# A change to a kernel

A Trainium2 kernel in raw Bass. Each change is traced through the code before it is run; then its result is given, and at the end why.

## The inputs

From the reference program:

~~~python
kernel_name = 'mk_lm_tower_d1_tok_ids512_r4_d8cc5d'
~~~

The reference program's inputs, by name, type and shape:

~~~text
x: int32 [32, 256]
L0_tok_emb_table: float32 [125, 128]
L0_tok_conv_w: float32 [128, 4, 2]
L0_attn_Wq: float32 [128, 128]
L0_attn_Wk: float32 [128, 128]
L0_attn_Wv: float32 [128, 128]
L0_attn_rel_pos_bias: float32 [1, 8, 127]
L0_ffn_gate_weight: float32 [16, 128]
L0_ffn_w1: float32 [16, 512, 128]
L0_ffn_w2: float32 [16, 128, 512]
~~~

## The kernel

This version passes the check below. Parts that the changes do not touch are left out, as marked.

~~~python
from contextlib import ExitStack
import concourse.bass as bass
from concourse import mybir
F32 = mybir.dt.float32
BF16 = mybir.dt.bfloat16
I32 = mybir.dt.int32
U32 = mybir.dt.uint32
ALU = mybir.AluOpType
ACT = mybir.ActivationFunctionType
AX = mybir.AxisListType
P = 128
BATCH, T, D = 32, 256, 128
NT = T // P
TILES = BATCH * NT
H, HD = 8, 16
VW = 32
VOCAB, CONTEXT, GROUP = 125, 2, 4
WINDOW = 64
NREL = 2 * WINDOW - 1
BIASW = NT * P + P
E, F = 16, 512
TOP_K = 2
CAP = BATCH * T + P
ZERO_ROW = E * CAP
BLOCKS = -(-(BATCH * T * TOP_K // P + E - 1) // 8) * 8
ZERO_PARTS = 16
UNROLL = 8
AHEAD = 2
EPS = 1e-5
TURNS = BLOCKS // UNROLL
assert TURNS - 2 == E
LOW = -3.0e38
TERMS = [(0, 0), (0, 1), (1, 0), (1, 1), (0, 2), (2, 0)]
KROWS = len(TERMS) * HD
POOL_CONSTANTS, DVE_CONSTANTS = 23, 16
IDENT_MADE, GROUPS_MADE = 7, 9
FIRST_STEP, LAST_STEP = -5, BATCH + 2
BIAS_STEP = -2
LOOP_FROM, LOOP_TO = 4, 24
def settled(eng, passed, b):
    if not isinstance(b.n, int):
        eng.sem_inc(passed, 1)
class Batch:
    def __init__(self, quad, off, in_loop):
        self.n = off + 4 * quad
        self.par = off % 2
        self.quarter = off % 4
        self.half = off // 2 + 2 * quad
        self.live = in_loop or 0 <= off < BATCH
def run_steps(eng, step):
    for s in range(FIRST_STEP, LOOP_FROM):
        step(lambda d: Batch(0, s + d, False))
    with eng.Fori(LOOP_FROM // 4, LOOP_TO // 4) as quad:
        for u in range(4):
            step(lambda d: Batch(quad, u + d, True))
    for s in range(LOOP_TO, LAST_STEP + 1):
        step(lambda d: Batch(0, s + d, False))
def run_turns(eng, turn):
    turn(0)
    with eng.Fori(1, TURNS - 1) as i:
        turn(i)
    turn(TURNS - 1)
def wait(eng, semaphore, count):
    if not isinstance(count, int) or count > 0:
        eng.wait_ge(semaphore, count)
def tower_kernel(nc, x, emb, conv_w, wq, wk, wv, rel_bias, gate_w, w1, w2, out):
    with ExitStack() as ctx:
        def sb(name, shape, dt=F32):
            return ctx.enter_context(nc.sbuf_tensor(name, shape, dt))
        def pb(name, shape=(P, 512), dt=F32):
            return ctx.enter_context(nc.psum_tensor(name, list(shape), dt))
        def sem(name):
            return ctx.enter_context(nc.semaphore(name))
        expert_rows = nc.dram_tensor("expert_rows", (ZERO_ROW + P, D), F32)
        bias_rows = nc.dram_tensor("bias_rows", (H, 512), F32)
# ... lines 76 to 80 left out
        earlier = sb("earlier", [P, P], BF16)
# ... lines 82 to 146 left out
        before = [sb(f"before{i}", [P, NT, E], BF16) for i in range(2)]
# ... lines 148 to 187 left out
        bank_a, bank_b, bank_c = pb("bank_a"), pb("bank_b"), pb("bank_c")
# ... lines 189 to 207 left out
        S = {n: sem(n) for n in names}
# ... lines 209 to 212 left out
        stacked = [sem(f"stacked{i}") for i in range(2)]
        STAT, LN2, RSTD2, ROUTE, COUNT, SLOT = 4, 4, 2, 8, 2, 4
        SP, PE, DVE = mybir.EngineType.SP, mybir.EngineType.PE, mybir.EngineType.DVE
        def plan_values(engine, at, largest_value):
            values = []
            for half in range(UNROLL // 4):
                _, four = nc.values_load_multi_w_load_instructions(
                    plan_i[0:1, bass.ds(at + 4 * half, 4)], engines=[engine], min_val=0, max_val=largest_value,
                    skip_runtime_bounds_check_because="the plan is made on the chip from counts and cut to this range")
                values += list(four)
            return values
        def zero_ends(eng, engine, half):
            for quad in range(2):
                first = E // 2 * half + 4 * quad
                _, ends = nc.values_load_multi_w_load_instructions(
                    end_i[0:1, first:first + 4], engines=[engine], min_val=0, max_val=ZERO_ROW - P,
                    skip_runtime_bounds_check_because="a region's start and a count of at most every token")
                for end in ends:
                    eng.dma_start(expert_rows[bass.ds(end, P), :], zeros[:, :]).then_inc(S["padded"], 16)
        def zero_sums(eng, first, last):
            eng.wait_ge(S["turned_mm"], H * BATCH)
            for i in range(first, last):
                part = sums[:, i * (E * F // ZERO_PARTS):(i + 1) * (E * F // ZERO_PARTS)]
                if eng is nc.vector:
                    ins = eng.memset(part, 0.0)
                else:
                    ins = eng.copy(part.rearrange("p (a b) -> p a b", b=P),
                                   zeros[:, :].unsqueeze(1).broadcast_to([P, E * F // ZERO_PARTS // P, P]))
                ins.then_inc(S["sums_zero"], 1)
        def route_logits(v, b):
            if b.live:
                v.wait_ge(S["logit_mm"], b.n + 1)
                v.tensor_copy(logits[:, :, :].rearrange("p t e -> p (t e)"), logit_ps).then_inc(S["route_dve"], 1)
        def route_largest(v, b):
            if b.live:
                v.wait_ge(S["route_dve"], ROUTE * b.n + 1)
                settled(v, S["vector_passed"], b)
                for t in range(NT):
                    v.max(largest[:, t, :], logits[:, t, :]).then_inc(S["route_dve"], 1)
        def route_index(v, b):
            if b.live:
                v.wait_ge(S["route_dve"], ROUTE * b.n + 1 + NT)
                settled(v, S["vector_passed"], b)
                for t in range(NT):
                    v.max_index(largest_at[:, t, :], largest[:, t, :], logits[:, t, :]).then_inc(S["route_dve"], 1)
        def route_choice(v, b):
            if b.live:
                v.wait_ge(S["route_dve"], ROUTE * b.n + 1 + 2 * NT)
                wait(v, S["chosen_kept"], b.n - 1)
                wait(v, S["slot_dve"], SLOT * b.n - SLOT)
                for k in range(TOP_K):
                    at = largest_at[:, :, k:k + 1].broadcast_to([P, NT, E])
                    ex = expert_f[:, :].unsqueeze(1).broadcast_to([P, NT, E])
                    v.tensor_tensor(chosen[b.par][:, k, :, :], ex, at, ALU.is_equal).then_inc(S["route_dve"], 1)
                v.tensor_tensor(gap_all[:, bass.ds(NT * b.n, NT)].unsqueeze(2), largest[:, :, 1:2],
                                largest[:, :, 0:1], ALU.subtract).then_inc(S["gap_done"], 1)
        def route_mask(v, b):
            if b.live:
                v.wait_ge(S["route_dve"], ROUTE * b.n + 1 + 2 * NT + TOP_K)
                v.wait_ge(S["gap_done"], b.n + 1)
                wait(v, S["rank_mm"], b.n - 1)
                wait(v, S["count_dve"], COUNT * b.n - COUNT)
                v.tensor_tensor(mask[b.par][:, :, :], chosen[b.par][:, 0, :, :], chosen[b.par][:, 1, :, :],
                                ALU.add).then_inc(S["route_dve"], 1)
        def route_count(v, b, tile):
            if b.live:
                cur, nxt, m = before[b.par], before[1 - b.par], mask[b.par]
                if tile == 0:
                    v.wait_ge(S["route_dve"], ROUTE * b.n + ROUTE)
                    wait(v, S["count_dve"], COUNT * b.n)
                    v.tensor_tensor(cur[:, 1, :], cur[:, 0, :], m[:, 0, :], ALU.add).then_inc(S["count_dve"], 1)
                else:
                    v.wait_ge(S["count_dve"], COUNT * b.n + 1)
                    wait(v, S["rank_mm"], b.n)
                    v.tensor_tensor(nxt[:, 0, :], cur[:, 1, :], m[:, 1, :], ALU.add).then_inc(S["count_dve"], 1)
        def place(v, b, stage):
            if not b.live:
                return
            if stage == 0:
                v.wait_ge(S["rank_mm"], b.n + 1)
                wait(v, S["slot_dve"], SLOT * b.n)
                v.tensor_tensor(slot[:, :, :], rank_ps.rearrange("p (t e) -> p t e", e=E),
                                region[:, :].unsqueeze(1).broadcast_to([P, NT, E]), ALU.add).then_inc(
                    S["slot_dve"], 1)
            if stage == 1:
                v.wait_ge(S["slot_dve"], SLOT * b.n + 1)
                v.tensor_tensor(slot_of[:, :, :, :], chosen[b.par][:, :, :, :],
                                slot[:, :, :].unsqueeze(1).broadcast_to([P, TOP_K, NT, E]), ALU.mult).then_inc(
                    S["slot_dve"], 1)
            if stage == 2:
                v.wait_ge(S["slot_dve"], SLOT * b.n + 2)
                v.tensor_reduce(slot_f[:, :], slot_of[:, :, :, :].rearrange("p k t e -> p (k t) e"), AX.X,
                                ALU.add).then_inc(S["slot_dve"], 1)
            if stage == 3:
                v.wait_ge(S["slot_dve"], SLOT * b.n + 3)
                wait(v, scattered[b.par], 16 * TOP_K * NT * b.half)
                v.tensor_copy(slot_i[b.par][:, :], slot_f[:, :]).then_inc(S["slot_dve"], 1)
        def finish_sync(sp):
            sp.wait_ge(S["plan_done"], 1)
# ... lines 312 to 314 left out
            for i in range(2):
                sp.wait_ge(scattered[i], 16 * TOP_K * TILES // 2)
            sp.wait_ge(S["val_mm"], 2 * BATCH)
            sp.wait_ge(S["plan_done"], 2)
            def load(turn):
                if not isinstance(turn, int):
                    sp.wait_ge(S["gates_done"], 1)
                    sp.dma_start(w2_nat[:, bass.ds(turn + -1, 1), :],
                                 w2[bass.ds(turn + -1, 1), :, :].rearrange("e d f -> d e f")).then_inc(S["w2_in"], 16)
                rows = plan_values(SP, UNROLL * turn, ZERO_ROW)
                for u, row in enumerate(rows):
                    wait(sp, S["block_turned"], UNROLL * turn + u - UNROLL + 1)
                    sp.dma_start(block_rows[u], expert_rows[bass.ds(row, P), :]).then_inc(block_in[u], 16)
# ... lines 328 to 333 left out
        def finish_scalar(act):
            act.wait_ge(S["gap_done"], BATCH)
            act.activation(gap_exp[:, :], gap_all[:, :], ACT.Exp).then_inc(S["gap_exp_done"], 1)
            act.wait_ge(S["plan_done"], 1)
            zero_ends(act, mybir.EngineType.Activation, 1)
            def copy_rows(k, u):
                act.wait_ge(S["block_turned"], k + 1)
                act.copy(blockT[u % 4], turn_ps[u % 4]).then_inc(S["blockT_done"], 1)
            def silu(k, u):
                act.wait_ge(S["up_mm"], k + 1)
                wait(act, S["summed"], k - 1)
                act.activation(hidden[u % 2], up_ps[u % 4][:, :], ACT.Silu).then_inc(S["silu_done"], 1)
            for u in range(AHEAD):
                copy_rows(u, u)
            def turn_of_blocks(turn):
                for u in range(UNROLL):
                    if not isinstance(turn, int) or turn < TURNS - 1 or u < UNROLL - AHEAD:
                        copy_rows(UNROLL * turn + u + AHEAD, u + AHEAD)
                    silu(UNROLL * turn + u, u)
# ... lines 353 to 357 left out
        def finish_vector(v):
            done = 0
            def link(ins):
                nonlocal done
                done += 1
                ins.then_inc(S["plan_dve"], 1)
                v.wait_ge(S["plan_dve"], done)
# ... lines 365 to 388 left out
            v.wait_ge(S["gap_exp_done"], 1)
            v.wait_ge(S["chosen_kept"], BATCH)
            v.wait_ge(S["val_mm"], 2 * BATCH)
            link(v.tensor_scalar(gap_exp1[:, :], gap_exp[:, :], 1.0, None, ALU.add))
            link(v.reciprocal(share[:, 0, :], gap_exp1[:, :]))
# ... lines 394 to 401 left out
            def add_hidden(turn):
                places = plan_values(DVE, 2 * P + UNROLL * turn, (E - 1) * F)
                for u, at in enumerate(places):
                    v.wait_ge(S["silu_done"], UNROLL * turn + u + 1)
                    wait(v, S["summed"], UNROLL * turn + u)
                    here = sums[:, bass.ds(at, F)]
                    v.tensor_tensor(here, here, hidden[u % 2], ALU.add).then_inc(S["summed"], 1)
# ... lines 409 to 428 left out
        def finish_tensor(pe):
            pe.wait_ge(S["count_dve"], COUNT * BATCH)
            pe.wait_ge(S["slot_dve"], SLOT * BATCH)
            pe.matmul(bank_c[:, 0:E], onesb[:, :], before[BATCH % 2][:, 0, :], start=True, stop=True).then_inc(
                S["count_mm"], 1)
# ... lines 434 to 436 left out
            mm.then_inc(S["plan_mm"], 1)
            pe.wait_ge(S["v_done"], BATCH)
            pe.wait_ge(S["w1_done"], BATCH)
            pe.wait_ge(S["o_norm_done"], BATCH)
            pe.wait_ge(S["oT_done"], BATCH)
            pe.wait_ge(S["plan_done"], 2)
            pe.wait_ge(S["exp_done"], H * BATCH)
            def turn_rows(turn, u):
                pe.wait_ge(block_in[u], 16 * turn + 16)
                pe.transpose(turn_ps[u % 4], block_rows[u], ident[:, :]).then_inc(S["block_turned"], 1)
            def products(turn):
                for u, at in enumerate(plan_values(PE, 2 * P + UNROLL * turn, (E - 1) * F)):
                    k = UNROLL * turn + u
                    if u < UNROLL - AHEAD:
                        turn_rows(turn, u + AHEAD)
                    elif not isinstance(turn, int) or turn < TURNS - 1:
                        turn_rows(turn + 1, u + AHEAD - UNROLL)
                    pe.wait_ge(S["blockT_done"], k + 1)
                    wait(pe, S["silu_done"], k - 3)
                    pe.matmul(up_ps[u % 4][:, :], blockT[u % 4], w1T[:, bass.ds(at, F)], start=True,
                              stop=True).then_inc(S["up_mm"], 1)
# ... lines 458 to 483 left out
        def _(sp):
# ... lines 485 to 489 left out
            def shift_bias():
                sp.wait_ge(S["bias_row"], 3)
                sp.dma_start(bias_rows[:, :], bias_ext[:, :]).then_inc(S["bias_in"], 16)
                sp.wait_ge(S["bias_in"], 16)
                shifted = bass.AP(bias_rows, 0, [[1, P], [512, H], [1, BIASW]])
                sp.dma_start(probs[:, :, 0:BIASW], shifted).then_inc(S["bias_wide"], 16)
            def step(at):
                if isinstance(at(0).n, int) and at(0).n == BIAS_STEP - 1:
                    shift_bias()
                b = at(5)
                if b.live:
                    wait(sp, S["onehot_done"], b.n - 1)
                    row = x[bass.ds(b.n, 1), :]
                    sp.dma_start(tok[b.par][:, :], row.partition_broadcast(P)).then_inc(tok_in[b.par], 16)
                    wait(sp, S["w1_mm"], b.n - 1)
                    rows = w1.rearrange("e f d -> (e f) d")[bass.ds(b.n * 2 * P, 2 * P), :]
                    sp.dma_start(w1_in[b.par][:, :, :], rows.rearrange("(t p) d -> p t d", p=P)).then_inc(
                        w1_loaded[b.par], 16)
                b = at(3)
                if b.live:
                    sp.wait_ge(S["split_pool"], b.n + 1)
                    sp.wait_ge(S["part2_done"], b.n + 1)
                    wait(sp, S["scores_mm"], H * b.n - H)
                    for i, (pq, pk) in enumerate(TERMS):
                        for side, part in ((0, pq), (1, pk)):
                            sp.dma_start(stack[b.par][i * HD:(i + 1) * HD, side, :, :],
                                         qk_part[b.par][:, side, part, :]).then_inc(stacked[b.par], 16)
            run_steps(sp, step)
            finish_sync(sp)
        @block.gpsimd
        def _(g):
            done = 0
            def tick(ins):
                nonlocal done
                done += 1
                ins.then_inc(S["const_pool"], 1)
            def made():
                g.wait_ge(S["const_pool"], done)
# ... lines 528 to 567 left out
            def step(at):
                b = at(-3)
                if b.live:
                    g.wait_ge(S["slot_dve"], SLOT * b.n + SLOT)
                    for k in range(TOP_K):
                        for t in range(NT):
# ... lines 574 to 586 left out
                        S["rstd_pool"], 1)
                b = at(3)
                if b.live:
                    g.wait_ge(S["rest_done"], b.n + 1)
                    g.wait_ge(S["part2_done"], b.n + 1)
                    part = qk_part[b.par]
                    g.tensor_tensor(part[:, :, 2, :], qk_rest[b.par][:, :, :], part[:, :, 1, :],
                                    ALU.subtract).then_inc(S["split_pool"], 1)
                b = at(-2)
                if b.live:
                    g.wait_ge(S["route_dve"], ROUTE * b.n + ROUTE)
                    keep = chosen_all[:, :, bass.ds(NT * b.n, NT), :]
                    settled(g, S["pool_passed"], b)
                    g.tensor_copy(keep, chosen[b.par][:, :, :, :]).then_inc(S["chosen_kept"], 1)
                b = at(1)
                if b.live:
                    g.wait_ge(S["scored_dve"], NT * H * b.n + NT * H)
                    wait(g, S["max_mm"], b.n - 1)
                    m, parts = row_max[b.par], max_parts[b.par]
                    settled(g, S["pool_passed"], b)
                    g.tensor_copy(parts[:, :, 0:H], m[:, :, :]).then_inc(S["max_split"], 1)
                    g.wait_ge(S["max_split"], 2 * b.n + 1)
                    g.tensor_tensor(parts[:, :, H:2 * H], m[:, :, :], parts[:, :, 0:H], ALU.subtract).then_inc(
                        S["max_split"], 1)
                b = at(-1)
                if b.live:
# ... lines 613 to 620 left out
        def _(act):
# ... lines 622 to 624 left out
            def step(at):
                def bias_piece(i):
                    if isinstance(at(0).n, int) and at(0).n == BIAS_STEP:
                        act.wait_ge(S["bias_ps"], i + 1)
                        act.copy(bias_flat[:, i * 512:(i + 1) * 512], bias_banks[i][:, :]).then_inc(
                            S["bias_done"], 1)
                def exp(b, h):
                    if b.live:
                        act.wait_ge(S["turned_mm"], H * b.n + h + 1)
                        wait(act, S["val_mm"], 2 * b.n - 1 + h // 4)
                        act.activation(probs[:, h, :], ps_turn[h % 2][:, :], ACT.Exp).then_inc(S["exp_done"], 1)
                exp(at(-1), 6)
                exp(at(-1), 7)
                b = at(0)
                if b.live:
                    act.wait_ge(S["max_mm"], b.n + 1)
                    wait(act, S["turned_mm"], H * b.n - H)
                    act.copy(maxT[b.par][0:2 * H, :], max_ps).then_inc(S["maxT_done"], 1)
                b = at(4)
                if b.live:
                    act.wait_ge(S["embed_mm"], b.n + 1)
                    if at(3).live:
                        act.wait_ge(S["xnT_mm"], at(3).n + 1)
                    h = hres[:, bass.ds(NT * b.n, NT), :].rearrange("p t d -> p (t d)")
                    act.activation(h, emb_ps, ACT.Relu).then_inc(S["relu_done"], 1)
                b = at(3)
                if b.live:
                    act.wait_ge(S["xnT_mm"], b.n + 1)
                    wait(act, S["v_mm"], b.n - 1)
                    act.copy(xnT[b.par][:, :], xnT_ps).then_inc(S["xnT_done"], 1)
                exp(at(0), 0)
                b = at(3)
                if b.live:
                    act.wait_ge(S["qk_mm"], b.n + 1)
                    wait(act, stacked[b.par], 32 * len(TERMS) * b.half)
                    act.copy(qk_part[b.par][:, :, 0, :], qk_ps.rearrange("p (s t) -> p s t", s=2)).then_inc(
                        S["part1_done"], 1)
                b = at(-2)
                if b.live:
                    act.wait_ge(S["xn2T_mm"], b.n + 1)
                    wait(act, S["logit_mm"], b.n)
                    act.copy(xn2T[:, :], xn2T_ps).then_inc(S["xn2T_done"], 1)
                b = at(-1)
                if b.live:
                    act.wait_ge(S["val_mm"], 2 * b.n + 2)
                    wait(act, S["o_mm"], b.n)
                    act.copy(oT[:, :], ps_val[:, :]).then_inc(S["oT_done"], 1)
                exp(at(0), 1)
                bias_piece(1)
                if isinstance(at(0).n, int) and at(0).n == BATCH:
                    zero_sums(act, 5, ZERO_PARTS)
                b = at(4)
                exp(at(0), 2)
                if b.live:
                    act.wait_ge(S["w1_mm"], b.n + 1)
                    act.copy(w1T[:, bass.ds(2 * P * b.n, 2 * P)], w1_ps).then_inc(S["w1_done"], 1)
                exp(at(0), 3)
                bias_piece(3)
                b = at(3)
                if b.live:
                    act.wait_ge(S["rest_done"], b.n + 1)
                    act.copy(qk_part[b.par][:, :, 1, :], qk_rest[b.par][:, :, :]).then_inc(S["part2_done"], 1)
                b = at(3)
                if b.live:
                    act.wait_ge(S["v_mm"], b.n + 1)
                    wait(act, S["val_mm"], 2 * b.n - 6)
                    act.copy(v_op[b.quarter][:, :, :, 0:HD],
                             v_ps.rearrange("p (t h d) -> p t h d", t=NT, d=HD)).then_inc(S["v_done"], 1)
                exp(at(0), 4)
                exp(at(0), 5)
# ... lines 695 to 698 left out
        def _(v):
# ... lines 700 to 717 left out
            for i in range(2):
                v.tensor_scalar(wqkT[:, i, :].rearrange("p (d h) -> p d h", h=H),
                                bank_a[:, i * P:(i + 1) * P].rearrange("p (h d) -> p d h", h=H),
                                HD ** -0.5 if i == 0 else 1.0, None, ALU.mult).then_inc(S["setup_dve"], 1)
            v.tensor_copy(wvT[:, :], bank_a[:, 2 * P:3 * P]).then_inc(S["setup_dve"], 1)
            v.tensor_copy(gateT[:, :], bank_a[:, 3 * P:3 * P + E]).then_inc(S["setup_dve"], 1)
# ... lines 724 to 740 left out
            def step(at):
                def bias_piece(i):
                    if isinstance(at(0).n, int) and at(0).n == BIAS_STEP:
                        v.wait_ge(S["bias_ps"], i + 1)
                        v.tensor_copy(bias_flat[:, i * 512:(i + 1) * 512], bias_banks[i][:, :]).then_inc(
                            S["bias_done"], 1)
                def score(h, t):
                    b = at(1)
                    if b.live:
                        if t == 0:
                            v.wait_ge(S["scores_mm"], H * b.n + h + 1)
                            wait(v, S["turned_mm"], H * b.n - 2 * H + h + 1)
                            if h == 0:
                                wait(v, S["max_split"], 2 * b.n - 2)
                            settled(v, S["vector_passed"], b)
                        u = P - P * t
                        v.tensor_tensor_reduce(scored[:, b.par, h, t * T:(t + 1) * T],
                                               ps_score[h % 2][:, t * T:(t + 1) * T], bias[:, h, u:u + T],
                                               1.0, LOW, ALU.add, ALU.max,
                                               row_max[b.par][:, t, h:h + 1]).then_inc(S["scored_dve"], 1)
                def tile_of(b, t):
                    return hres[:, bass.ds(NT * b.n + t, 1), :].rearrange("p t d -> p (t d)")
                if isinstance(at(1).n, int) and at(1).n == 0:
                    v.wait_ge(S["bias_done"], 6)
                score(0, 0)
                place(v, at(-3), 0)
                score(0, 1)
                b = at(4)
                if b.live:
                    v.wait_ge(tok_in[b.par], 16 * b.half + 16)
                    wait(v, S["embed_mm"], b.n - 1)
                    v.tensor_scalar(onehot[b.par][:, 1:1 + T], tok[b.par][:, :], float(VOCAB - 1), vocab_f[:, 0:1],
                                    ALU.min, ALU.is_equal).then_inc(S["onehot_done"], 1)
                place(v, at(-3), 1)
                b = at(-2)
                if b.live:
                    wait(v, S["xn2_done"], NT * b.n)
                    v.wait_ge(S["rstd2_pool"], RSTD2 * b.n + RSTD2)
                    wait(v, scattered[b.par], 16 * TOP_K * NT * b.half)
                    wait(v, S["xn2T_mm"], b.n - 1)
                    for t in range(NT):
                        v.tensor_scalar(xn2[b.par][:, t, :], tile_of(b, t), moments2[:, t, 0:1],
                                        rstd2[:, t:t + 1], ALU.subtract, ALU.mult).then_inc(S["xn2_done"], 1)
                score(1, 0)
                place(v, at(-3), 2)
# ... lines 786 to 789 left out
                b = at(3)
                if b.live:
                    v.wait_ge(S["part1_done"], b.n + 1)
                    wait(v, S["split_pool"], b.n - 1)
                    v.tensor_tensor(qk_rest[b.par][:, :, :], qk_ps.rearrange("p (s t) -> p s t", s=2),
                                    qk_part[b.par][:, :, 0, :], ALU.subtract).then_inc(S["rest_done"], 1)
                if isinstance(at(0).n, int) and at(0).n == BATCH + 1:
                    zero_sums(v, 0, 5)
                score(3, 0)
                b = at(4)
                if b.live:
                    v.wait_ge(S["relu_done"], b.n + 1)
                    wait(v, S["xn_done"], NT * b.n - NT)
                    settled(v, S["vector_passed"], b)
                    for t in range(NT):
                        v.bn_stats(stats[b.par][:, t, :], tile_of(b, t)).then_inc(S["stat_dve"], 1)
# ... lines 806 to 816 left out
                route_largest(v, at(-2))
                if b.live:
                    v.wait_ge(S["rstd_pool"], 2 * b.n + 2)
                    wait(v, S["xnT_mm"], b.n - 1)
                    for t in range(NT):
                        v.tensor_scalar(xn[b.par][:, t, :], tile_of(b, t), moments[b.par][:, t, 0:1],
                                        rstd[b.par][:, t:t + 1], ALU.subtract, ALU.mult).then_inc(S["xn_done"], 1)
                bias_piece(2)
                score(5, 1)
                route_index(v, at(-2))
                b = at(-1)
                if b.live:
                    v.wait_ge(S["o_mm"], b.n + 1)
                    o = o_ps.rearrange("p (c w) -> p c w", w=VW)
                    wait(v, S["o_norm_done"], b.n)
                    v.reciprocal(o_rec[:, :].unsqueeze(2), o[:, :, HD:HD + 1]).then_inc(S["o_chain"], 1)
                score(6, 0)
                route_choice(v, at(-2))
                if b.live:
                    v.wait_ge(S["o_chain"], b.n + 1)
                    wait(v, S["hres_done"], b.n)
                    v.tensor_tensor(o_norm[:, :, :].rearrange("p t (h d) -> p (t h) d", d=HD), o[:, :, 0:HD],
                                    o_rec[:, :].unsqueeze(2).broadcast_to([P, NT * H, HD]), ALU.mult).then_inc(
                        S["o_norm_done"], 1)
                score(6, 1)
                route_mask(v, at(-2))
                if b.live:
                    v.wait_ge(S["o_norm_done"], b.n + 1)
                    h = hres[:, bass.ds(NT * b.n, NT), :]
                    v.tensor_tensor(h, h, o_norm[:, :, :], ALU.add).then_inc(S["hres_done"], 1)
                bias_piece(4)
                score(7, 0)
                route_count(v, at(-2), 0)
                if b.live:
                    v.wait_ge(S["hres_done"], b.n + 1)
                    wait(v, S["xn2_done"], NT * b.n)
                    settled(v, S["vector_passed"], b)
                    for t in range(NT):
                        v.bn_stats(stats2[:, t, :], tile_of(b, t)).then_inc(S["ln2_dve"], 1)
# ... lines 856 to 865 left out
        def _(pe):
# ... lines 867 to 885 left out
            def step(at):
                def bias_piece(i):
                    if not isinstance(at(0).n, int) or at(0).n != BIAS_STEP:
                        return
                    pe.wait_ge(S["bias_wide"], 16)
                    pe.wait_ge(S["bias_row"], 3)
                    h, u = divmod(i * 512, BIASW)
                    done = 0
                    while done < 512:
                        n = min(BIASW - u, 512 - done)
                        mm = pe.matmul(bias_banks[i][:, done:done + n], anti[:, :], probs[:, h, u:u + n],
                                       start=True, stop=True)
                        done, u, h = done + n, 0, h + 1
                    mm.then_inc(S["bias_ps"], 1)
                def score(h):
                    b = at(1)
                    if b.live:
                        if h == 0:
                            pe.wait_ge(stacked[b.par], 32 * len(TERMS) * b.half + 32 * len(TERMS))
                        wait(pe, S["scored_dve"], NT * (H * b.n + h - 1))
                        st = stack[b.par]
                        for t in range(NT):
                            mm = pe.matmul(ps_score[h % 2][:, t * T:(t + 1) * T], st[:, 0, h, t * P:(t + 1) * P],
                                           st[:, 1, h, :], start=True, stop=True)
                        mm.then_inc(S["scores_mm"], 1)
                def turn(b, h):
                    if not b.live:
                        return
                    wait(pe, S["exp_done"], H * b.n + h - 1)
                    pe.wait_ge(S["scored_dve"], NT * (H * b.n + h + 1))
                    bank = ps_turn[h % 2]
                    for j in range(NT):
                        for t in range(NT):
# ... lines 919 to 921 left out
                    if h == 0:
                        pe.wait_ge(S["maxT_done"], b.n + 1)
                    pe.matmul(bank[:, :].rearrange("p (j t) -> p j t", j=NT), minus_sel[:, h, :],
                              maxT[b.par][:, :].unsqueeze(1).broadcast_to([P, NT, T]),
                              start=False, stop=True, skip_group_check=True).then_inc(S["turned_mm"], 1)
                def values(b, group):
                    if not b.live:
                        return
                    pe.wait_ge(S["exp_done"], H * b.n + 4 * group + 4)
                    pe.wait_ge(S["v_done"], b.n + 1)
                    if group == 0:
                        wait(pe, S["oT_done"], b.n)
                    for j in range(NT):
                        for q in range(4):
                            h = 4 * group + q
                            mm = pe.matmul(ps_val[VW * q:VW * (q + 1), group * T:(group + 1) * T],
                                           v_op[b.quarter][:, j, h, :], probs[:, h, j * T:(j + 1) * T],
                                           start=(j == 0), stop=(j == NT - 1))
                    mm.then_inc(S["val_mm"], 1)
                if isinstance(at(1).n, int) and at(1).n == 0:
                    pe.wait_ge(S["bias_done"], 6)
                score(0)
# ... lines 944 to 947 left out
                if b.live:
                    pe.wait_ge(S["max_split"], 2 * b.n + 2)
                    if at(-3).live:
                        wait(pe, S["slot_dve"], SLOT * at(-3).n + 1)
                    for t in range(NT):
                        mm = pe.transpose(max_ps[:, t * P:(t + 1) * P], max_parts[b.par][:, t, :], identb[:, :])
                    mm.then_inc(S["max_mm"], 1)
                b = at(4)
                if b.live:
                    pe.wait_ge(S["onehot_done"], b.n + 1)
                    wait(pe, S["v_done"], b.n - 1)
                    wait(pe, S["w1_done"], b.n)
                    for t in range(NT):
                        for k in range(CONTEXT):
                            mm = pe.matmul(emb_ps[:, t * D:(t + 1) * D],
                                           onehot[b.par][0:VOCAB, t * P + k:t * P + k + P], table[0:VOCAB, k, :],
                                           start=(k == 0), stop=(k == CONTEXT - 1))
                    mm.then_inc(S["embed_mm"], 1)
                b = at(3)
                if b.live:
                    pe.wait_ge(S["xn_done"], NT * b.n + NT)
                    wait(pe, S["v_done"], b.n)
                    pe.wait_ge(S["w1_done"], b.n + 1)
                    for t in range(NT):
                        mm = pe.transpose(xnT_ps[:, t * P:(t + 1) * P], xn[b.par][:, t, :], ident[:, :])
                    mm.then_inc(S["xnT_mm"], 1)
                bias_piece(0)
                score(2)
                turn(at(0), 0)
                b = at(3)
                if b.live:
                    pe.wait_ge(S["xnT_done"], b.n + 1)
                    prev = at(-2)
                    if prev.live:
                        pe.wait_ge(S["o_norm_done"], prev.n + 1)
                    for side in range(2):
                        mm = pe.matmul(qk_ps[:, side * T:(side + 1) * T], wqkT[:, side, :], xnT[b.par][:, :],
                                       start=True, stop=True)
                    mm.then_inc(S["qk_mm"], 1)
                b = at(-2)
                if b.live:
                    pe.wait_ge(S["xn2_done"], NT * b.n + NT)
                    if at(0).live:
                        pe.wait_ge(S["maxT_done"], at(0).n + 1)
                    elif at(-3).live:
                        pe.wait_ge(S["slot_dve"], SLOT * at(-3).n + 1)
                    for t in range(NT):
                        mm = pe.transpose(xn2T_ps[:, t * P:(t + 1) * P], xn2[b.par][:, t, :], ident[:, :])
                    mm.then_inc(S["xn2T_mm"], 1)
                bias_piece(1)
                values(at(-1), 1)
# ... lines 999 to 1001 left out
                if b.live:
                    pe.wait_ge(S["xn2T_done"], b.n + 1)
                    for t in range(NT):
                        mm = pe.matmul(logit_ps[:, t * E:(t + 1) * E], xn2T[:, t * P:(t + 1) * P], gateT[:, :],
                                       start=True, stop=True)
                    mm.then_inc(S["logit_mm"], 1)
                bias_piece(2)
                b = at(4)
                if b.live:
                    pe.wait_ge(w1_loaded[b.par], 16 * b.half + 16)
                    pe.wait_ge(S["relu_done"], b.n + 1)
                    prev = at(3)
                    if prev.live:
                        pe.wait_ge(S["xnT_done"], prev.n + 1)
                    for t in range(2):
                        mm = pe.transpose(w1_ps[:, t * P:(t + 1) * P], w1_in[b.par][:, t, :], ident[:, :])
                    mm.then_inc(S["w1_mm"], 1)
                score(4)
                turn(at(0), 2)
                bias_piece(3)
                b = at(-1)
                if b.live:
                    pe.wait_ge(S["oT_done"], b.n + 1)
                    other = at(3)
                    if other.live:
                        pe.wait_ge(S["part1_done"], other.n + 1)
                        pe.wait_ge(S["rest_done"], other.n + 1)
                    for t in range(NT):
                        for group in range(2):
                            c = t * 2 + group
                            mm = pe.transpose(o_ps[:, c * P:(c + 1) * P],
                                              oT[:, group * T + t * P:group * T + (t + 1) * P], ident[:, :])
                    mm.then_inc(S["o_mm"], 1)
                score(5)
                turn(at(0), 3)
                bias_piece(4)
                b = at(3)
                if b.live:
                    other = at(4)
                    if other.live:
                        pe.wait_ge(S["w1_done"], other.n + 1)
                    for t in range(NT):
                        mm = pe.matmul(v_ps[:, t * D:(t + 1) * D], xnT[b.par][:, t * P:(t + 1) * P], wvT[:, :],
                                       start=True, stop=True)
                    mm.then_inc(S["v_mm"], 1)
                score(6)
                turn(at(0), 4)
# ... lines 1049 to 1051 left out
                values(at(0), 0)
                b = at(-2)
                if b.live:
                    pe.wait_ge(S["route_dve"], ROUTE * b.n + ROUTE)
                    pe.wait_ge(S["count_dve"], COUNT * b.n + 1)
                    for t in range(NT):
                        pe.matmul(rank_ps[:, t * E:(t + 1) * E], earlier[:, :], mask[b.par][:, t, :],
                                  start=True, stop=False)
                        mm = pe.matmul(rank_ps[:, t * E:(t + 1) * E], onesb[:, :], before[b.par][:, t, :],
                                       start=False, stop=True)
                    mm.then_inc(S["rank_mm"], 1)
            run_steps(pe, step)
            finish_tensor(pe)
_INS = ["x", "L0_tok_emb_table", "L0_tok_conv_w", "L0_attn_Wq", "L0_attn_Wk", "L0_attn_Wv", "L0_attn_rel_pos_bias",
        "L0_ffn_gate_weight", "L0_ffn_w1", "L0_ffn_w2"]
def kernel(**inputs):
# ... lines 1068 to 1073 left out
    for name in _INS:
        a = _np.ascontiguousarray(inputs[name])
        arrays[f"in_{name}"] = a
        args.append(nc.dram_tensor(f"in_{name}", a.shape, _mybir.dt.from_np(a.dtype), kind="ExternalInput").ap())
    out = nc.dram_tensor("out_0", (BATCH, T, D), _mybir.dt.float32, kind="ExternalOutput").ap()
# ... lines 1079 to 1082 left out
~~~

## The check

Each version is built for the chip and then run in the instruction-level simulator with its race detector on. The run must end, and the outputs must be finite and agree with the reference within bounds. A version can fail by a data race, a semaphore race, a deadlock, NaN or inf, wrong values, a read of memory that it has not written, or a refusal by the build. The simulator fills memory that was never written with NaN and refuses most reads of bytes that still belong to an earlier tile. The race detector takes semaphore waits and drains, with what follows from them, as order. Queue order serves between TensorE's matmuls and transposes, except in the row-tile case below; on another engine it does not order a compute instruction's write after an earlier compute instruction's read, whatever the distance. It also counts as data races, when nothing orders them, two engines on one PSUM bank and 32-partition quadrant, reads included; two matmuls from different row tiles of one tiling mode into one bank and quadrant; and two Pool instructions in which different Q7 cores both read or both write the same 16 partitions, the cores being counted from each operand's start partition. A wait on an engine's compute instruction covers its earlier compute instructions. Most reads of SBUF or PSUM bytes last written under another tensor's name are refused, padding included.

## Change 1, to the kernel above

~~~diff
--- before.py
+++ after.py
@@ -258,8 +258,6 @@
         def route_choice(v, b):
             if b.live:
                 v.wait_ge(S["route_dve"], ROUTE * b.n + 1 + 2 * NT)
-                wait(v, S["chosen_kept"], b.n - 1)
-                wait(v, S["slot_dve"], SLOT * b.n - SLOT)
                 for k in range(TOP_K):
                     at = largest_at[:, :, k:k + 1].broadcast_to([P, NT, E])
                     ex = expert_f[:, :].unsqueeze(1).broadcast_to([P, NT, E])
@@ -269,9 +267,6 @@
         def route_mask(v, b):
             if b.live:
                 v.wait_ge(S["route_dve"], ROUTE * b.n + 1 + 2 * NT + TOP_K)
-                v.wait_ge(S["gap_done"], b.n + 1)
-                wait(v, S["rank_mm"], b.n - 1)
-                wait(v, S["count_dve"], COUNT * b.n - COUNT)
                 v.tensor_tensor(mask[b.par][:, :, :], chosen[b.par][:, 0, :, :], chosen[b.par][:, 1, :, :],
                                 ALU.add).then_inc(S["route_dve"], 1)
         def route_count(v, b, tile):
@@ -283,14 +278,12 @@
                     v.tensor_tensor(cur[:, 1, :], cur[:, 0, :], m[:, 0, :], ALU.add).then_inc(S["count_dve"], 1)
                 else:
                     v.wait_ge(S["count_dve"], COUNT * b.n + 1)
-                    wait(v, S["rank_mm"], b.n)
                     v.tensor_tensor(nxt[:, 0, :], cur[:, 1, :], m[:, 1, :], ALU.add).then_inc(S["count_dve"], 1)
         def place(v, b, stage):
             if not b.live:
                 return
             if stage == 0:
                 v.wait_ge(S["rank_mm"], b.n + 1)
-                wait(v, S["slot_dve"], SLOT * b.n)
                 v.tensor_tensor(slot[:, :, :], rank_ps.rearrange("p (t e) -> p t e", e=E),
                                 region[:, :].unsqueeze(1).broadcast_to([P, NT, E]), ALU.add).then_inc(
                     S["slot_dve"], 1)
@@ -498,17 +491,15 @@
                     shift_bias()
                 b = at(5)
                 if b.live:
-                    wait(sp, S["onehot_done"], b.n - 1)
+                    wait(sp, S["w1_mm"], b.n - 1)
                     row = x[bass.ds(b.n, 1), :]
                     sp.dma_start(tok[b.par][:, :], row.partition_broadcast(P)).then_inc(tok_in[b.par], 16)
-                    wait(sp, S["w1_mm"], b.n - 1)
                     rows = w1.rearrange("e f d -> (e f) d")[bass.ds(b.n * 2 * P, 2 * P), :]
                     sp.dma_start(w1_in[b.par][:, :, :], rows.rearrange("(t p) d -> p t d", p=P)).then_inc(
                         w1_loaded[b.par], 16)
                 b = at(3)
                 if b.live:
                     sp.wait_ge(S["split_pool"], b.n + 1)
-                    sp.wait_ge(S["part2_done"], b.n + 1)
                     wait(sp, S["scores_mm"], H * b.n - H)
                     for i, (pq, pk) in enumerate(TERMS):
                         for side, part in ((0, pq), (1, pk)):
@@ -587,7 +578,6 @@
                         S["rstd_pool"], 1)
                 b = at(3)
                 if b.live:
-                    g.wait_ge(S["rest_done"], b.n + 1)
                     g.wait_ge(S["part2_done"], b.n + 1)
                     part = qk_part[b.par]
                     g.tensor_tensor(part[:, :, 2, :], qk_rest[b.par][:, :, :], part[:, :, 1, :],
@@ -601,7 +591,6 @@
                 b = at(1)
                 if b.live:
                     g.wait_ge(S["scored_dve"], NT * H * b.n + NT * H)
-                    wait(g, S["max_mm"], b.n - 1)
                     m, parts = row_max[b.par], max_parts[b.par]
                     settled(g, S["pool_passed"], b)
                     g.tensor_copy(parts[:, :, 0:H], m[:, :, :]).then_inc(S["max_split"], 1)
@@ -631,43 +620,39 @@
                 def exp(b, h):
                     if b.live:
                         act.wait_ge(S["turned_mm"], H * b.n + h + 1)
-                        wait(act, S["val_mm"], 2 * b.n - 1 + h // 4)
                         act.activation(probs[:, h, :], ps_turn[h % 2][:, :], ACT.Exp).then_inc(S["exp_done"], 1)
                 exp(at(-1), 6)
                 exp(at(-1), 7)
                 b = at(0)
                 if b.live:
                     act.wait_ge(S["max_mm"], b.n + 1)
-                    wait(act, S["turned_mm"], H * b.n - H)
                     act.copy(maxT[b.par][0:2 * H, :], max_ps).then_inc(S["maxT_done"], 1)
                 b = at(4)
                 if b.live:
-                    act.wait_ge(S["embed_mm"], b.n + 1)
                     if at(3).live:
                         act.wait_ge(S["xnT_mm"], at(3).n + 1)
+                    else:
+                        act.wait_ge(S["embed_mm"], b.n + 1)
                     h = hres[:, bass.ds(NT * b.n, NT), :].rearrange("p t d -> p (t d)")
                     act.activation(h, emb_ps, ACT.Relu).then_inc(S["relu_done"], 1)
                 b = at(3)
                 if b.live:
-                    act.wait_ge(S["xnT_mm"], b.n + 1)
-                    wait(act, S["v_mm"], b.n - 1)
+                    if not at(4).live:
+                        act.wait_ge(S["xnT_mm"], b.n + 1)
                     act.copy(xnT[b.par][:, :], xnT_ps).then_inc(S["xnT_done"], 1)
                 exp(at(0), 0)
                 b = at(3)
                 if b.live:
                     act.wait_ge(S["qk_mm"], b.n + 1)
-                    wait(act, stacked[b.par], 32 * len(TERMS) * b.half)
                     act.copy(qk_part[b.par][:, :, 0, :], qk_ps.rearrange("p (s t) -> p s t", s=2)).then_inc(
                         S["part1_done"], 1)
                 b = at(-2)
                 if b.live:
                     act.wait_ge(S["xn2T_mm"], b.n + 1)
-                    wait(act, S["logit_mm"], b.n)
                     act.copy(xn2T[:, :], xn2T_ps).then_inc(S["xn2T_done"], 1)
                 b = at(-1)
                 if b.live:
                     act.wait_ge(S["val_mm"], 2 * b.n + 2)
-                    wait(act, S["o_mm"], b.n)
                     act.copy(oT[:, :], ps_val[:, :]).then_inc(S["oT_done"], 1)
                 exp(at(0), 1)
                 bias_piece(1)
@@ -687,7 +672,6 @@
                 b = at(3)
                 if b.live:
                     act.wait_ge(S["v_mm"], b.n + 1)
-                    wait(act, S["val_mm"], 2 * b.n - 6)
                     act.copy(v_op[b.quarter][:, :, :, 0:HD],
                              v_ps.rearrange("p (t h d) -> p t h d", t=NT, d=HD)).then_inc(S["v_done"], 1)
                 exp(at(0), 4)
@@ -749,9 +733,6 @@
                     if b.live:
                         if t == 0:
                             v.wait_ge(S["scores_mm"], H * b.n + h + 1)
-                            wait(v, S["turned_mm"], H * b.n - 2 * H + h + 1)
-                            if h == 0:
-                                wait(v, S["max_split"], 2 * b.n - 2)
                             settled(v, S["vector_passed"], b)
                         u = P - P * t
                         v.tensor_tensor_reduce(scored[:, b.par, h, t * T:(t + 1) * T],
@@ -768,16 +749,13 @@
                 b = at(4)
                 if b.live:
                     v.wait_ge(tok_in[b.par], 16 * b.half + 16)
-                    wait(v, S["embed_mm"], b.n - 1)
                     v.tensor_scalar(onehot[b.par][:, 1:1 + T], tok[b.par][:, :], float(VOCAB - 1), vocab_f[:, 0:1],
                                     ALU.min, ALU.is_equal).then_inc(S["onehot_done"], 1)
                 place(v, at(-3), 1)
                 b = at(-2)
                 if b.live:
-                    wait(v, S["xn2_done"], NT * b.n)
                     v.wait_ge(S["rstd2_pool"], RSTD2 * b.n + RSTD2)
                     wait(v, scattered[b.par], 16 * TOP_K * NT * b.half)
-                    wait(v, S["xn2T_mm"], b.n - 1)
                     for t in range(NT):
                         v.tensor_scalar(xn2[b.par][:, t, :], tile_of(b, t), moments2[:, t, 0:1],
                                         rstd2[:, t:t + 1], ALU.subtract, ALU.mult).then_inc(S["xn2_done"], 1)
@@ -790,7 +768,6 @@
                 b = at(3)
                 if b.live:
                     v.wait_ge(S["part1_done"], b.n + 1)
-                    wait(v, S["split_pool"], b.n - 1)
                     v.tensor_tensor(qk_rest[b.par][:, :, :], qk_ps.rearrange("p (s t) -> p s t", s=2),
                                     qk_part[b.par][:, :, 0, :], ALU.subtract).then_inc(S["rest_done"], 1)
                 if isinstance(at(0).n, int) and at(0).n == BATCH + 1:
@@ -799,7 +776,6 @@
                 b = at(4)
                 if b.live:
                     v.wait_ge(S["relu_done"], b.n + 1)
-                    wait(v, S["xn_done"], NT * b.n - NT)
                     settled(v, S["vector_passed"], b)
                     for t in range(NT):
                         v.bn_stats(stats[b.par][:, t, :], tile_of(b, t)).then_inc(S["stat_dve"], 1)
@@ -817,7 +793,6 @@
                 route_largest(v, at(-2))
                 if b.live:
                     v.wait_ge(S["rstd_pool"], 2 * b.n + 2)
-                    wait(v, S["xnT_mm"], b.n - 1)
                     for t in range(NT):
                         v.tensor_scalar(xn[b.par][:, t, :], tile_of(b, t), moments[b.par][:, t, 0:1],
                                         rstd[b.par][:, t:t + 1], ALU.subtract, ALU.mult).then_inc(S["xn_done"], 1)
@@ -828,13 +803,11 @@
                 if b.live:
                     v.wait_ge(S["o_mm"], b.n + 1)
                     o = o_ps.rearrange("p (c w) -> p c w", w=VW)
-                    wait(v, S["o_norm_done"], b.n)
                     v.reciprocal(o_rec[:, :].unsqueeze(2), o[:, :, HD:HD + 1]).then_inc(S["o_chain"], 1)
                 score(6, 0)
                 route_choice(v, at(-2))
                 if b.live:
                     v.wait_ge(S["o_chain"], b.n + 1)
-                    wait(v, S["hres_done"], b.n)
                     v.tensor_tensor(o_norm[:, :, :].rearrange("p t (h d) -> p (t h) d", d=HD), o[:, :, 0:HD],
                                     o_rec[:, :].unsqueeze(2).broadcast_to([P, NT * H, HD]), ALU.mult).then_inc(
                         S["o_norm_done"], 1)
@@ -849,7 +822,6 @@
                 route_count(v, at(-2), 0)
                 if b.live:
                     v.wait_ge(S["hres_done"], b.n + 1)
-                    wait(v, S["xn2_done"], NT * b.n)
                     settled(v, S["vector_passed"], b)
                     for t in range(NT):
                         v.bn_stats(stats2[:, t, :], tile_of(b, t)).then_inc(S["ln2_dve"], 1)
@@ -912,7 +884,6 @@
                     if not b.live:
                         return
                     wait(pe, S["exp_done"], H * b.n + h - 1)
-                    pe.wait_ge(S["scored_dve"], NT * (H * b.n + h + 1))
                     bank = ps_turn[h % 2]
                     for j in range(NT):
                         for t in range(NT):
@@ -928,7 +899,6 @@
                     if not b.live:
                         return
                     pe.wait_ge(S["exp_done"], H * b.n + 4 * group + 4)
-                    pe.wait_ge(S["v_done"], b.n + 1)
                     if group == 0:
                         wait(pe, S["oT_done"], b.n)
                     for j in range(NT):
@@ -955,8 +925,10 @@
                 b = at(4)
                 if b.live:
                     pe.wait_ge(S["onehot_done"], b.n + 1)
-                    wait(pe, S["v_done"], b.n - 1)
-                    wait(pe, S["w1_done"], b.n)
+                    if at(2).live:
+                        pe.wait_ge(S["v_done"], at(2).n + 1)
+                    else:
+                        wait(pe, S["w1_done"], b.n)
                     for t in range(NT):
                         for k in range(CONTEXT):
                             mm = pe.matmul(emb_ps[:, t * D:(t + 1) * D],
@@ -966,8 +938,8 @@
                 b = at(3)
                 if b.live:
                     pe.wait_ge(S["xn_done"], NT * b.n + NT)
-                    wait(pe, S["v_done"], b.n)
-                    pe.wait_ge(S["w1_done"], b.n + 1)
+                    if not at(4).live:
+                        wait(pe, S["v_done"], b.n)
                     for t in range(NT):
                         mm = pe.transpose(xnT_ps[:, t * P:(t + 1) * P], xn[b.par][:, t, :], ident[:, :])
                     mm.then_inc(S["xnT_mm"], 1)
@@ -987,9 +959,7 @@
                 b = at(-2)
                 if b.live:
                     pe.wait_ge(S["xn2_done"], NT * b.n + NT)
-                    if at(0).live:
-                        pe.wait_ge(S["maxT_done"], at(0).n + 1)
-                    elif at(-3).live:
+                    if not at(0).live and at(-3).live:
                         pe.wait_ge(S["slot_dve"], SLOT * at(-3).n + 1)
                     for t in range(NT):
                         mm = pe.transpose(xn2T_ps[:, t * P:(t + 1) * P], xn2[b.par][:, t, :], ident[:, :])
@@ -1009,10 +979,8 @@
                 b = at(4)
                 if b.live:
                     pe.wait_ge(w1_loaded[b.par], 16 * b.half + 16)
-                    pe.wait_ge(S["relu_done"], b.n + 1)
-                    prev = at(3)
-                    if prev.live:
-                        pe.wait_ge(S["xnT_done"], prev.n + 1)
+                    if not at(3).live:
+                        pe.wait_ge(S["relu_done"], b.n + 1)
                     for t in range(2):
                         mm = pe.transpose(w1_ps[:, t * P:(t + 1) * P], w1_in[b.par][:, t, :], ident[:, :])
                     mm.then_inc(S["w1_mm"], 1)
@@ -1024,7 +992,6 @@
                     pe.wait_ge(S["oT_done"], b.n + 1)
                     other = at(3)
                     if other.live:
-                        pe.wait_ge(S["part1_done"], other.n + 1)
                         pe.wait_ge(S["rest_done"], other.n + 1)
                     for t in range(NT):
                         for group in range(2):
@@ -1052,7 +1019,6 @@
                 values(at(0), 0)
                 b = at(-2)
                 if b.live:
-                    pe.wait_ge(S["route_dve"], ROUTE * b.n + ROUTE)
                     pe.wait_ge(S["count_dve"], COUNT * b.n + 1)
                     for t in range(NT):
                         pe.matmul(rank_ps[:, t * E:(t + 1) * E], earlier[:, :], mask[b.par][:, t, :],
~~~

### Trace

1. Diff, hunk by hunk:
 - `route_choice`, `route_mask`, `route_count`, `place`: VectorE drops waits on `chosen_kept`, `slot_dve`, `gap_done`, `rank_mm`, `count_dve` (tiles `chosen`, `mask`, `before`, `slot`, `largest`).
 - SP: the `tok` load waits `w1_mm` instead of `onehot_done`; the stack load drops `part2_done`.
 - Pool: drops `rest_done` (split) and `max_mm` (`max_parts`).
 - ScalarE: drops `val_mm`, `turned_mm`, `v_mm`, `stacked`, `logit_mm`, `o_mm`; relu waits `xnT_mm` of `at(3)` instead of `embed_mm`; the `xnT` wait becomes conditional.
 - VectorE step: drops `turned_mm`, `max_split`, `embed_mm`, `xn2_done`, `xn2T_mm`, `split_pool`, `xn_done`, `xnT_mm`, `o_norm_done`, `hres_done`.
 - TensorE: drops `scored_dve` in `turn`, `v_done` in `values`, `route_dve` before rank; rearranges `w1_done`, `v_done`, `maxT_done`, `relu_done`, `xnT_done`, `part1_done`.
 No shape, operand or increment changes.

2. `chosen[b.par]` at b=2, VectorE step 4: is Pool's copy of batch 0 finished? Pool copies it in step 2 and does batch 2's `rstd2_pool` later, in its step 3 (`at(-1)`). VectorE's `xn2` in step 4 waits `rstd2_pool` for batch 2, before `route_choice`. The slot multiply of batch 0 ran in VectorE step 3; stage 1 of batch 1 in step 4 waits `SLOT * b.n + 1` = 5, above batch 0's 4. Both reads are ordered.

3. `gap_done`: batch b's gap reads `largest`, which `route_largest` of b+1 overwrites. That waits `route_dve` at 8(b+1)+1, an increment of `route_logits`, issued on VectorE after the gap. A wait on a compute instruction covers its engine's earlier compute instructions, so the overwrite is ordered.

4. `mask[b.par]` and `before[1 - b.par][:, 0]`: rank matmuls of b-2 and b-1 read them. In step b+2, `place(v, at(-3), 0)` handles b-1 and waits `rank_mm` >= b before mask and count. At b=1 that is 1; at b=31 it is 31. `slot`: stage 0 of b waits `rank_mm` b+1; PE's rank waited `count_dve` 2b+1, a VectorE instruction of step b+2 issued after stage 1 of b-1. Closed.

5. SP `tok`: batch b-2's reader is `onehot`. `w1_mm` >= b-1 means the w1 transposes of b-2, issued after its embed matmuls, which waited `onehot_done`. The same chain through `tok_in` protects `onehot[b.par]` from the embed of b-2. No cycle arises, since batch b-2's w1 does not need batch b's tokens. Stack load: `split_pool` follows `part2_done`, which follows `rest_done`, which follows `part1_done`; Pool's dropped `rest_done` closes the same way.

6. Can `qk_part[b.par]` be rewritten while the 12 DMAs of b-2 still read it? `act` waits `qk_mm` b+1. PE step b-3 begins with `score(0)` of `at(1)` = b-2, waiting `stacked` at 192(half-1)+192 = 192·half, the full count of 12·16 for that batch. The qk matmul comes later in that step, so `qk_mm` carries the DMA completions. `qk_rest`: VectorE waits `part1_done`, which follows that chain and SP's earlier `split_pool` wait. Pool's part 2 follows `part2_done`. Closed.

7. `probs`: `exp(b, h)` waits `turned_mm` 8b+h+1. `values(at(0), 0)` of b-1 stands in step b-1, ahead of all turns of b. `values(at(-1), 1)` stands in step b before `turn(at(0), 4)`. Both readings precede in TensorE order. The turns for h=1,5,6,7 are in left-out lines; ScalarE's `exp(at(-1), 6)` fits turns 6 and 7 in the following step.

8. Other ScalarE targets:
 - `maxT` b: `max_mm` of step b follows turns of b-2.
 - `xnT` b: `xnT_mm` follows v matmul of b-2 (step b-5).
 - `xn2T` b: step b+2 follows logits of b-1 (step b+1).
 - `oT` b: `val_mm` 2b+2 comes in step b+1, after `o_mm` of b-1 in step b.
 - `v_op` quarter: `v_mm` b in step b-3 follows `values(at(-1), 1)` of b-4 there.
 - relu: PE issues embed of `at(4)` before xnT of `at(3)`; step -4 takes the else arm. The xnT copy skips its wait only when relu has just made it.

9. `score`: `scored` of b-2 was read by turns before PE's `score(h)` of b (same caveat on hidden turns); `row_max` was read by Pool before `max_split` 2b-2, which PE's max transposes of b-2 awaited ahead of `scores_mm` for b. `max_parts` is covered likewise: `scored_dve` of b follows `scores_mm` of b, which follows `max_mm` of b-2.

10. `xn`, `stats`: relu of b waits `xnT_mm` of b-1, so `relu_done` covers the transposes of b-2 and `xn_done` 2b. `xn2`: the `rank_mm` wait of step 4 covers `xn2T_mm` of b-2; `rstd2_pool` of b depends on VectorE statistics made after xn2 of b-1 (part left out). `o_rec` and `o_norm`: the previous step waited `o_norm_done` and `hres_done` for b-1. `stats2`: `hres_done` b+1 is a VectorE instruction after xn2 of b-1.

11. TensorE reads: `turn(at(0), 0)` follows the max transposes, which waited `max_split` 2b+2; Pool had waited `scored_dve` 16b+16, so all scores of b exist. `values(b, 0)` waits `exp_done` 8b+4, in ScalarE order long after `v_done` of b (step b-3), also at b=31. Rank: `count_dve` 2b+1 follows the wait on `route_dve` 8b+8.

12. PSUM sharing, where the Trainium skill's PSUM page makes overlapping engine access to one bank and quadrant an error. Embed b waits `v_done` b-1 when `at(2)` is live; in ScalarE step b-5 the w1 copy of b-1 precedes the v copy of b-2, so `w1_done` b is included. b=1 takes `w1_done` 1. xnT of b inherits embed b+1's waits: `v_done` b and `w1_done` b+1. At b=31 its own `v_done` 31 follows `w1_done` 32 in step 27.

13. xn2T: `turn(at(0), 0)` already waited `maxT_done`; with `at(0)` dead (steps 32, 33) the `slot_dve` arm remains. w1: the qk matmul of `at(3)` waited `xnT_done`, which ScalarE issues after relu of `at(4)`; step -4 keeps `relu_done`. o: `rest_done` includes `part1_done`. No bank loses its order.

14. The order that each removed wait gave to a later conflicting access follows from a remaining one; no increment changed and the `w1_mm` wait moved ahead of the `tok` load closes no cycle (step 5), so a new deadlock or semaphore ambiguity is unlikely. The riskiest access is the rewriting of `qk_part` against the stack DMAs, closed by `score(0)`'s `stacked` wait. The forecast is a pass, with small doubt from the left-out turns.

Verdict before the run: it passes the check (chance of passing: 90 in 100).

### Result

The version passed the check.

## Why change 1 passed

A near version failed with a data race:

~~~text
PsumBankConflict: PSUM bank conflict (core 0): PE WRITE(bank_a) and the earlier Activation READ(bank_a) both use PSUM bank 5, partitions 0-31, and nothing orders them: the earlier instruction is Activation instruction #4 and engine PE is only synchronized with Activation instructions through #3.
Prior Instruction I-1457 : ACT TensorCopy wait:S[w1_mm]>=1 out=[dt.float32@w1T_set:[[8192, 128], [1, 256]]] in=[dt.float32@bank_a_set+256:[[512, 128], [1, 256]]]  update:S[w1_done]++1
[cut]
~~~

From that version to this one:

~~~diff
--- before.py
+++ after.py
@@ -926,5 +926,8 @@
                 if b.live:
                     pe.wait_ge(S["onehot_done"], b.n + 1)
-                    wait(pe, S["v_done"], b.n - 1)
+                    if at(2).live:
+                        pe.wait_ge(S["v_done"], at(2).n + 1)
+                    else:
+                        wait(pe, S["w1_done"], b.n)
                     for t in range(NT):
                         for k in range(CONTEXT):
~~~

The deciding rule is the check's: two engines on one PSUM bank and 32-partition quadrant race unless waits order them, reads included. The Trainium skill's PSUM page calls such overlap a hardware error.

The weakest place is the embed matmul of batch 1, in step -3. ScalarE may still be copying batch 0's `w1_ps` out of bank_a. There `at(2).n` is -1, so the else arm runs `wait(pe, S["w1_done"], b.n)` with 1, which is the increment of that copy.

The near version had `wait(pe, S["v_done"], b.n - 1)` alone. For batch 1 the count is 0, and `wait` emits nothing for a constant 0. Its message names the ScalarE read (`S[w1_mm]>=1`, `update:S[w1_done]++1`) against a PE write of bank_a. The PE instruction is cut off; it is likely batch 1's embed.

From batch 2 on, `v_done` at b-1 suffices. In step b-5 ScalarE copies w1 of b-1 before v of b-2, and a wait on a compute instruction covers its engine's earlier compute instructions. The xnT transpose of batch b comes after embed b+1 on TensorE. At b=31 its own `v_done` wait of 31 covers `w1_done` 32.

The kernel before the change had `wait(pe, S["w1_done"], b.n)` at every embed.

The trace in hindsight. Step 12 decided it: it took up PSUM sharing, without naming bank_a, and found that "b=1 takes `w1_done` 1", the very wait whose absence made the near version fail. Its counts hold on recount: `v_done` b-1 in the steady state, and 31 with `w1_done` 32 from step 27 at the end.



Steps 7 and 9 lean on hidden turns; step 8 on a block whose batch index is not printed for the logits; steps 2 and 10 on hidden Pool and statistics lines. The pass settles these doubts for the simulator's run. Step 14 named `qk_part` as the riskiest access; its `stacked` closure stands, with 192·half recounted.

To carry over. When a direct wait is replaced by one implied through an engine's later instruction, check the first batches, where the substitute's count is 0 and no wait is emitted, as well as the last, where its carrier is no longer live.
